# A change to a kernel

A Trainium2 kernel in raw Bass. Each change is traced through the code before it is run; then its result is given, and at the end why.

## The inputs

The reference program's inputs, by name, type and shape:

~~~text
x: float32 [4, 512, 256]
ctx_1024: float32 [4, 1024, 256]
mask_BxSxS2_bf1: bool [4, 512, 1024]
L0_xattn_w_sim: float32 [768]
L0_xattn_b_sim: float32 [1]
L0_xattn_W_qv: float32 [1024, 256]
L0_xattn_b_qv: float32 [256]
L0_ffn_gate_w: float32 [12, 256]
L0_ffn_expert_bias: float32 [12]
L0_ffn_w1: float32 [8, 512, 256]
L0_ffn_w2: float32 [8, 256, 512]
L1_xattn_Wq: float32 [256, 256]
L1_xattn_Wkv: float32 [256, 512]
L1_xattn_Wo: float32 [256, 256]
L1_ffn_Wg: float32 [256, 8]
L1_ffn_alpha: float32 [8]
L1_ffn_ln_w: float32 [8, 256]
L1_ffn_ln_b: float32 [8, 256]
L1_ffn_fc1_w: float32 [8, 256, 1024]
L1_ffn_fc1_b: float32 [8, 1024]
L1_ffn_fc2_w: float32 [8, 1024, 256]
L1_ffn_fc2_b: float32 [8, 256]
~~~

## The kernel

This version passes the check below. Parts that the changes do not touch are left out, as marked.

~~~python
from collections import namedtuple
from contextlib import ExitStack
import numpy as np
import concourse.bass as bass
from concourse import mybir
F32 = mybir.dt.float32
BF16 = mybir.dt.bfloat16
F32R = mybir.dt.float32r
I32 = mybir.dt.int32
U8 = mybir.dt.uint8
ALU = mybir.AluOpType
ACT = mybir.ActivationFunctionType
# ... lines 13 to 15 left out
B, S, D = 4, 512, 256
# ... lines 17 to 91 left out
def attention0(nc, m, dram):
    with ExitStack() as ctx:
# ... lines 94 to 148 left out
        with nc.Block() as block:
# ... lines 150 to 184 left out
            def _(pe):
# ... lines 186 to 196 left out
                def scores(b, t):
                    q = b % 2
                    if t == 0:
                        pe.wait_ge(s["u_lo"], b * KD + KD)
                        pe.wait_ge(s["raw_lo"], b * 4 + 2)
                    if b or t == LAST:
                        pe.wait_ge(s["exp_done"], b * TB + t if b else 1)
                    elif t == 2:
                        pe.wait_ge(s["enc_t_ready"], KD)
                    ts = slice(t * P, (t + 1) * P)
                    for half in range(2):
                        hs = slice(half * 512, (half + 1) * 512)
                        mm = three_passes([(u_hi[q][:, k, ts], u_lo[q][:, k, ts], ct_hi[q][:, k, hs], ct_lo[q][:, k, hs])
                                           for k in range(KD)], bank(b, t)[:, hs], True, True)
                    mm.then_inc(s["qk_done"], 1)
                def turn(g):
                    pe.wait_ge(s["prob_ready"], g + 1)
                    for half, done in enumerate(("tp_lo", "tp_hi")):
                        if g:
                            pe.wait_ge(s["pt_lo"], g * 2 + half - 1)
                        for j in range(JC // 2):
                            at = half * 512 + j * P
                            mm = nc.tensor.transpose(tp[half][:, j * P:(j + 1) * P], prob[g % 2][:, at:at + P], ident)
                        mm.then_inc(s[done], 1)
                def values(b, pair, part):
                    q = b % 2
                    pe.wait_ge(s["pt_lo"], (b * TB + pair * 2 + 2) * 2)
                    if pair == 0 and part == 0:
                        pe.wait_ge(s["raw_lo"], b * 4 + 4)
                        if b:
                            pe.wait_ge(s["hq_a"], b)
                            pe.wait_ge(s["hq_d"], b)
                    ts = slice(pair * 2 * P, (pair + 1) * 2 * P)
                    js = range(part * (JC // 2), (part + 1) * (JC // 2))
                    for k in range(KD):
                        ks = slice(k * P, (k + 1) * P)
                        mm = three_passes([(cn_hi[q][:, j, ks], cn_lo[q][:, j, ks], pt_hi[:, j, ts], pt_lo[:, j, ts])
                                           for j in js], av[:, k * S + ts.start:k * S + ts.stop], part == 0, part == 1)
                    if pair and part:
                        mm.then_inc(s["av_done"], 1)
# ... lines 237 to 286 left out
                scores(0, 0)
                scores(0, 1)
                scores(0, 2)
                turn(0)
                scores(0, 3)
# ... lines 292 to 296 left out
                values(0, 0, 0)
                for b in range(1, B + 1):
                    p, now, more = b - 1, b < B, b < B - 1
                    if now:
                        scores(b, 0)
# ... lines 302 to 311 left out
                    values(p, 0, 1)
                    if now:
                        scores(b, 1)
# ... lines 315 to 317 left out
                    values(p, 1, 0)
                    if now:
                        scores(b, 2)
                        turn(b * TB + 1)
                    weighted_rows(p)
                    values(p, 1, 1)
                    if now:
                        scores(b, 3)
                        turn(b * TB + 2)
                        values(b, 0, 0)
# ... lines 328 to 610 left out
def attention1(nc, m, dram, e):
    with ExitStack() as ctx:
# ... lines 613 to 644 left out
        xb = ps("xb", [P, S])
        av = ps("av", [P, S])
        ident = m.const[:, C_IDENT:C_IDENT + P]
        names = ("wo_in y0_in0 y0_in1 y1_in y2_in y3_in x_sum sum_p sum_d1 sum_d2 sum_d3 x_bn stat sqrt_done ctx_in0 ctx_in1 ctx_in2 ctx_in3 mask_in mfin_ready minf_ready ctx_hi ctx_lo xn_ready xn_tp "
                 "xn_hi xn_lo q_done q_hi q_lo k_done k_hi k_lo v_done v_in qk_done max_done exp_done inv_done prob_ready "
                 "tp_lo tp_hi pt_act pt_dve av_done att_ready proj_done x_ready").split()
# ... lines 651 to 729 left out
        def gpsimd(pool):
# ... lines 731 to 742 left out
            def add_experts(b, k):
                part = (b - 1) * 2 + k
# ... lines 745 to 753 left out
                pool.wait_ge(s["sum_p"], (part + 1) * TB)
                if k:
                    pool.wait_ge(s[f"sum_d{b}"], 16)
                nc.gpsimd.dma_start(m.x[:, b * TB:(b + 1) * TB, :], scaled[k], accum_op=ALU.add).then_inc(s[f"sum_d{b}"], 16)
            pool.wait_ge(s["xn_ready"], TB)
            for k in range(2):
                add_experts(1, k)
            for b in range(B):
                for u in range(UP):
                    normal(b, u)
                    if b == 0 and u < 2:
                        add_experts(2, u)
                    if b == 0 and 1 <= u <= 2:
                        add_experts(3, u - 1)
                    if b < B - 1:
                        if u in (3, 5):
                            ctx_low(b + 1, u - 3)
                            ctx_low(b + 1, u - 2)
                        if u >= TB:
                            mask_tile(pool, b + 1, u - TB)
        def tensor(pe):
            def three_passes(out, parts):
                pairs = [p for part in parts for p in three(*part)]
                for n, (lhs, rhs) in enumerate(pairs):
                    mm = nc.tensor.matmul(out, lhs, rhs, start=(n == 0), stop=(n == len(pairs) - 1))
                return mm
            def turn_x(k, bank):
                for t in range(TB):
                    mm = nc.tensor.transpose(bank[:, t * P:(t + 1) * P], xn[:, t, k * P:(k + 1) * P], ident)
                mm.then_inc(s["xn_tp"], 1)
            def k_proj(c, half, bank):
                cs = slice(c * P, (c + 1) * P)
                hs = slice(half * 512, (half + 1) * 512)
                three_passes(bank, [(wkv_hi[:, k, cs], wkv_lo[:, k, cs], ctx_hi[:, k, hs], ctx_lo[:, k, hs])
                                       for k in range(KD)]).then_inc(s["k_done"], 1)
            def q_proj(c, bank, ahead=False):
                cs = slice(c * P, (c + 1) * P)
                for k in range(KD):
                    if ahead:
                        pe.wait_ge(s["xn_lo"], k + 1)
                    pairs = three(wq_hi[:, k, cs], wq_lo[:, k, cs], xn_hi[:, k, :], xn_lo[:, k, :])
                    for n, (lhs, rhs) in enumerate(pairs):
                        mm = nc.tensor.matmul(bank, lhs, rhs, start=(k == 0 and n == 0), stop=(k == KD - 1 and n == 2))
                mm.then_inc(s["q_done"], 1)
            def v_proj(c, bank):
                for j in range(2):
                    js = slice((c * 2 + j) * P, (c * 2 + j + 1) * P)
                    mm = three_passes(bank[:, j * D:(j + 1) * D],
                                      [(ctx_hi[:, k, js], ctx_lo[:, k, js], wkv_hi[:, k, D:2 * D], wkv_lo[:, k, D:2 * D])
                                       for k in range(KD)])
                mm.then_inc(s["v_done"], 1)
            def scores(b, u):
                hp, t = divmod(u, TB)
                ts = slice(t * P, (t + 1) * P)
                if t == 0:
                    pe.wait_ge(s["k_lo"], (b * KD + hp) * 2 + 2)
                    pe.wait_ge(s["q_lo" if b or u else "q_hi"], b * KD + hp + 1)
                if b or u:
                    pe.wait_ge(s["max_done"], unit(b, u, 0))
                for half in range(2):
                    hs = slice(half * 512, (half + 1) * 512)
                    for n, (qx, kx) in enumerate(three(q_hi, q_lo, k_hi, k_lo)):
                        if b == 0 and u == 0 and n == 2:
                            pe.wait_ge(s["q_lo"], 1)
                        for side in range(2):
                            rows = slice(side * HD, (side + 1) * HD)
                            mm = nc.tensor.matmul(sc[side][:, hs], qx[rows, hp, ts], kx[rows, hp, hs],
                                                  start=(n == 0), stop=(n == 2))
                mm.then_inc(s["qk_done"], 1)
            def turn(b, u, side):
                n = unit(b, u, side)
                pe.wait_ge(s["prob_ready"], n + 1)
                for half, (done, kept) in enumerate((("tp_lo", "pt_act"), ("tp_hi", "pt_dve"))):
                    if n:
                        pe.wait_ge(s[kept], n)
                    for j in range(JC // 2):
                        at = half * 512 + j * P
                        mm = nc.tensor.transpose(tp[half][:, j * P:(j + 1) * P], prob[(2 * u + side) % 4][:, at:at + P], ident)
                    mm.then_inc(s[done], 1)
            def values(b, m, part):
# ... lines 834 to 841 stand in the diff
                                              pt[side][:, j, pair_cols(pair)], start=(j == 0), stop=(j == JC - 1))
                if part:
                    mm.then_inc(s["av_done"], 1)
            def project(b, half, bank):
                for t in range(2):
                    for k in range(KD):
                        mm = nc.tensor.matmul(bank[:, t * D:(t + 1) * D], heads_out(b, k, half)[:, t * P:(t + 1) * P],
                                              wo[:, k, :], start=(k == 0), stop=(k == KD - 1))
                mm.then_inc(s["proj_done"], 1)
            pe.wait_ge(e["split_lo"], PARTS)
            pe.wait_ge(e["y_ready"], 2 + NB)
            k_proj(0, 0, xb[:])
            k_proj(0, 1, av[:])
            k_proj(1, 0, sc[0][:, 0:512])
            k_proj(1, 1, sc[0][:, 512:1024])
            v_proj(0, sc[1][:, 0:512])
            v_proj(1, sc[1][:, 512:1024])
            pe.wait_ge(s["k_lo"], 2)
            v_proj(2, av[:])
            v_proj(3, xb[:])
            for _ in range(17):
                nc.tensor.matmul(tp[0][:], ctx_hi[:, 0, 0:P], ctx_hi[:, 0, 0:S], start=True, stop=True)
            pe.wait_ge(s["xn_ready"], TB)
            for k in range(KD):
                turn_x(k, tp[k])
            pe.wait_ge(s["v_in"], 4)
# ... lines 868 to 895 stand in the diff
                    v_proj(0, xb[:])
                turn(b, 1, 0)
                if before:
                    pe.wait_ge(s["v_in"], b * 4 + 1)
# ... lines 900 to 926 stand in the diff
                        pe.wait_ge(s["x_ready"], b * 2)
# ... lines 928 to 963 stand in the diff
            pe.wait_ge(s["pt_dve"], B * UP * 2)
            project(B - 1, 1, tp[1])
        def scalar(act):
            def x_norm(b, t):
                act.wait_ge(s["stat"], 15)
                nc.scalar.activation(xn[:, t, :], m.x[:, ds(b * TB + t, 1), :].rearrange("p a d -> p (a d)"), ACT.Identity,
                                     scale=m.rstd[:, ds(b * TB + t, 1)], bias=m.nmr[:, ds(b * TB + t, 1)]).then_inc(s["xn_ready"], 1)
            def ctx_high(b, p):
                k, hs = ctx_piece(p)
                act.wait_ge(s[f"ctx_in{p}"], b * 16)
                act.wait_ge(s["v_in"], b * 4)
                nc.scalar.activation(ctx_hi[:, k, hs], ctx_raw(b, p), ACT.Copy).then_inc(s["ctx_hi"], 1)
            def x_high(b, k, bank):
                act.wait_ge(s["xn_tp"], b * KD + k + 1)
                nc.scalar.activation(xn_hi[:, k, :], bank[:], ACT.Copy).then_inc(s["xn_hi"], 1)
            def k_high(b, c, half, bank):
                act.wait_ge(s["k_done"], (b * KD + c) * 2 + half + 1)
                nc.scalar.activation(k_hi[:, c, half * 512:(half + 1) * 512], bank, ACT.Copy).then_inc(s["k_hi"], 1)
            def q_high(b, c, bank):
                act.wait_ge(s["q_done"], b * KD + c + 1)
                nc.scalar.activation(q_hi[:, c, :], bank[:], ACT.Copy, scale=SCALE).then_inc(s["q_hi"], 1)
            def keep_v(b, c, bank):
                act.wait_ge(s["v_done"], b * 4 + c + 1)
                nc.scalar.activation(v[:, 2 * c:2 * c + 2, :, :],
                                     bank.rearrange("p (j h d) -> p j h d", h=H, d=HD), ACT.Copy).then_inc(s["v_in"], 1)
            def exponentials(b, u, side):
                w = (2 * u + side) % 4
                act.wait_ge(s["max_done"], unit(b, u, side) + 1)
                nc.scalar.activation(prob[w][:], prob[w][:], ACT.Exp, scale=-1.0, bias=nmax[:, w:w + 1],
                                     accum_out=rsum[:, w:w + 1]).then_inc(s["exp_done"], 1)
            def keep_first(b, u, side):
                t = u % TB
                act.wait_ge(s["tp_lo"], unit(b, u, side) + 1)
                nc.scalar.activation(pt[side][:, 0:4, t * P:(t + 1) * P], tp[0][:].rearrange("p (j i) -> p j i", i=P),
                                     ACT.Copy).then_inc(s["pt_act"], 1)
            def keep_heads(b, m):
                hp, pair = divmod(m, 2)
                act.wait_ge(s["av_done"], b * 4 + m + 1)
                nc.scalar.activation(heads_out(b, hp, pair), av[:, pair_cols(pair)], ACT.Copy).then_inc(s["att_ready"], 1)
            def keep_and_exp(b, u):
                if u:
                    keep_first(b, u - 1, 0)
                elif b:
                    keep_first(b - 1, 7, 0)
                exponentials(b, u, 0)
                exponentials(b, u, 1)
            def root(b, more, steps):
                act.wait_ge(s["stat"], steps)
                nc.scalar.activation(m.std[:, cols(b, more)], m.var[:, cols(b, more)], ACT.Sqrt,
                                     bias=m.const[:, C_EPS:C_EPS + 1]).then_inc(s["sqrt_done"], 1)
            act.sem_inc(s["ctx_hi"], PIECES)
            k_high(0, 0, 0, xb[:])
            k_high(0, 0, 1, av[:])
            k_high(0, 1, 0, sc[0][:, 0:512])
            k_high(0, 1, 1, sc[0][:, 512:1024])
            keep_v(0, 0, sc[1][:, 0:512])
            keep_v(0, 1, sc[1][:, 512:1024])
            keep_v(0, 2, av[:])
            keep_v(0, 3, xb[:])
            root(0, 1, 6)
            for k in range(KD):
                x_high(0, k, tp[k])
            q_high(0, 0, xb)
            for b in range(B):
                before, more = b > 0, b < B - 1
                if before:
# ... lines 1030 to 1044 stand in the diff
                if before:
                    keep_v(b, 1, xb[:])
# ... lines 1047 to 1055 stand in the diff
                if more:
                    ctx_high(b + 1, 0)
                    ctx_high(b + 1, 1)
# ... lines 1059 to 1093 stand in the diff
        def vector(dve):
            def x_low(b, k, bank):
                dve.wait_ge(s["xn_hi"], b * KD + k + 1)
                nc.vector.tensor_tensor(xn_lo[:, k, :], bank[:], xn_hi[:, k, :], ALU.subtract).then_inc(s["xn_lo"], 1)
            def add_experts(n):
                half, k, t = n // TB, n // 2 % 2, n // TB * 2 + n % 2
                if n % TB == 0:
                    dve.wait_ge(s[f"y0_in{half}"], 32)
                if k:
                    dve.wait_ge(s["x_sum"], n - 1)
                nc.vector.scalar_tensor_tensor(m.x[:, t, :], y_of[0][k][:, t, :], m.g[:, k, t:t + 1], m.x[:, t, :],
                                               ALU.mult, ALU.add).then_inc(s["x_sum"], 1)
            def summed(b):
                if b:
                    dve.wait_ge(s[f"sum_d{b}"], 32)
                else:
                    dve.wait_ge(s["x_sum"], 2 * TB)
                batch_stats(nc, m, b).then_inc(s["x_bn"], 1)
            def k_low(b, c, half, bank):
                hs = slice(half * 512, (half + 1) * 512)
                dve.wait_ge(s["k_hi"], (b * KD + c) * 2 + half + 1)
                nc.vector.tensor_tensor(k_lo[:, c, hs], bank, k_hi[:, c, hs], ALU.subtract).then_inc(s["k_lo"], 1)
            def q_low(b, c, bank):
                dve.wait_ge(s["q_hi"], b * KD + c + 1)
                nc.vector.scalar_tensor_tensor(q_lo[:, c, :], bank[:], SCALE, q_hi[:, c, :],
                                               ALU.mult, ALU.subtract).then_inc(s["q_lo"], 1)
            def maximum(b, u, side):
                t, w = u % TB, (2 * u + side) % 4
                if side == 0:
                    dve.wait_ge(s["qk_done"], b * UP + u + 1)
                    dve.wait_ge(s["minf_ready"], b * TB + t + 1)
                apart(m, dve)
                nc.vector.tensor_tensor_reduce(out=prob[w][:], in0=sc[side][:], in1=minf[:, t, :], scale=-1.0,
                                               scalar=BIG, op0=ALU.add, op1=ALU.min,
                                               accum_out=nmax[:, w:w + 1]).then_inc(s["max_done"], 1)
            def invert(b, u, side):
                w = (2 * u + side) % 4
                dve.wait_ge(s["exp_done"], unit(b, u, side) + 1)
                nc.vector.reciprocal(rinv[:, w:w + 1], rsum[:, w:w + 1]).then_inc(s["inv_done"], 1)
            def keep_second(b, u, side):
                t = u % TB
                dve.wait_ge(s["tp_hi"], unit(b, u, side) + 1)
                nc.vector.tensor_copy(pt[side][:, 4:8, t * P:(t + 1) * P], tp[1][:].rearrange("p (j i) -> p j i", i=P)
                                      ).then_inc(s["pt_dve"], 1)
            def add_projection(b, half, bank):
                dve.wait_ge(s["proj_done"], b * 2 + half + 1)
                xs = m.x[:, ds(b * TB + 2 * half, 2), :]
                nc.vector.tensor_tensor(xs, xs, bank[:].rearrange("p (t d) -> p t d", d=D),
                                        ALU.add).then_inc(s["x_ready"], 1)
            def new_stats(b):
                dve.wait_ge(s["x_ready"], b * 2 + 2)
                batch_stats(nc, m, b).then_inc(s["x_bn"], 1)
            def both_maxima(b, u):
                maximum(b, u, 0)
                maximum(b, u, 1)
            def keep_and_inverse(b, u):
                if u:
                    keep_second(b, u - 1, 0)
                elif b:
                    keep_second(b - 1, 7, 0)
                invert(b, u, 0)
                invert(b, u, 1)
            def late_scale(b, more, steps, roots):
                inverse_std(nc, m, dve, s["stat"], s["sqrt_done"], cols(b, more), steps, roots)
                nc.vector.scalar_tensor_tensor(m.nmr[:, cols(b, more)], m.mean[:, cols(b, more)], -1.0, m.rstd[:, cols(b, more)],
                                               ALU.mult, ALU.mult).then_inc(s["stat"], 1)
            k_low(0, 0, 0, xb[:])
            k_low(0, 0, 1, av[:])
            k_low(0, 1, 0, sc[0][:, 0:512])
            k_low(0, 1, 1, sc[0][:, 512:1024])
            for n in range(TB):
                add_experts(n)
            for n in range(TB, 2 * TB):
                add_experts(n)
            summed(0)
            dve.wait_ge(s["x_bn"], 1)
            variance(nc, m, dve, s["stat"], cols(0))
            inverse_std(nc, m, dve, s["stat"], s["sqrt_done"], cols(0))
            for t in range(TB):
                normalise(nc, m, xn[:, t, :], t).then_inc(s["xn_ready"], 1)
            for k in range(KD):
                x_low(0, k, tp[k])
            q_low(0, 0, xb)
            for b in range(B):
                before, more = b > 0, b < B - 1
                both_maxima(b, 0)
                if before:
# ... lines 1181 to 1188 stand in the diff
                if b == 0:
                    summed(1)
                q_low(b, 1, xb)
                keep_and_inverse(b, 1)
                keep_second(b, 0, 1)
                both_maxima(b, 2)
                keep_second(b, 1, 0)
                invert(b, 2, 0)
                invert(b, 2, 1)
                keep_second(b, 1, 1)
                if not before:
                    summed(2)
                both_maxima(b, 3)
                keep_and_inverse(b, 3)
                keep_second(b, 2, 1)
                if b == 0:
                    summed(3)
                    dve.wait_ge(s["x_bn"], B)
                    variance(nc, m, dve, s["stat"], cols(1, B - 1), 7)
                both_maxima(b, 4)
                if b == 0:
                    late_scale(1, B - 1, 7, 2)
                if before:
                    add_projection(b - 1, 0, xb)
                keep_and_inverse(b, 4)
                if before:
                    add_projection(b - 1, 1, xb)
                keep_second(b, 3, 1)
                both_maxima(b, 5)
# ... lines 1218 to 1233 stand in the diff
                keep_and_inverse(b, 7)
                keep_second(b, 6, 1)
                if before:
                    new_stats(b - 1)
            keep_second(B - 1, 7, 0)
            keep_second(B - 1, 7, 1)
            dve.wait_ge(s["x_bn"], 2 * B - 1)
            variance(nc, m, dve, s["stat"], cols(0, B - 1), 15)
            late_scale(0, B - 1, 15, 3)
            add_projection(B - 1, 0, xb)
            add_projection(B - 1, 1, tp[1])
        return Programs(sync, tensor, scalar, vector, gpsimd, s)
def experts(nc, m, dram, layer):
    first = layer == 0
    ne = 12 if first else E
    F = 512 if first else 1024
    FC = F // P
    FH = FC // 2
    HC = FH * P
    WL = LANES if first else 2
    PAIRS = T // 2
    TPX = 3
    ACT_TILES = 4
    LAST = slice(T - TB, T)
    DVE_LOW, PE_LOW, DVE_LAST = ((0, 1, 2, 3), (4, 5), (6, 7)) if first else ((0, 1), (2, 3, 4), (5, 6, 7))
    HIGH_AT = (1, 3, 5, 7) if first else (3, 5)
    LOW_LATE = PE_LOW[len(PE_LOW):] if first else PE_LOW[-1:]
    LANES_ACT = 8 if first else 0
    CH = FC // 2
    STEPS = 6
    tag = "b_" if first else "d_"
    with ExitStack() as ctx:
        sem = lambda n: nc.alloc_semaphore(name=tag + n)
        sb = lambda n, s, d=F32: ctx.enter_context(nc.sbuf_tensor(tag + n, s, d))
        ident = m.const[:, C_IDENT:C_IDENT + P]
        c16 = lambda at, n: m.c16[:, at - C_ONES:at - C_ONES + n]
        w2 = sb("w2", [P, E, FC, 2, D], F32R)
        if first:
            w1 = [sb(f"w1_{q}", [P, KD, F])[:] for q in range(WL)]
            xn_all = sb("xn_all", [P, T, D])[:]
            raw = sb("raw", [P, PARTS, 512])
        else:
            xw = sb("xw", [P, T * D])
            xn_all = xw[:].rearrange("p (t d) -> p t d", d=D)
            w1 = [xw[:, q * KD * F:(q + 1) * KD * F].rearrange("p (k f) -> p k f", f=F) for q in range(WL)]
            b1, ln_w, ln_b = m.b1, m.ln_w, m.ln_b
            b2 = sb("b2", [P, E, D])
        gate_slot = sb("gate_slot", [P, NBX])
        gate_at = sb("gate_at", [P, NBX], I32)
        row_slot = sb("row_slot", [P, NBX], I32)
        take_slot = sb("take_slot", [P, NBX], I32)
        expert_of = sb("expert_of", [1, NBX], I32)
        g = m.g if first else sb("g", [P, 2, T])
        wz = sb("wz", [P, T])
        scratch = ExitStack()
        sr = lambda n, s, d=F32: scratch.enter_context(nc.sbuf_tensor(tag + n, s, d))
        logit = sr("logit", [P, ne, T])
        logit2 = sr("logit2", [P, ne, T])
        grid = sr("grid", [P, ne, T])
        cum = sr("cum", [P, E * T + 1])
        over = sr("over", [P, E, T])
        place = sr("place", [P, E, T])
        spot = sr("spot", [P, 2, E, T])
        val = sr("val", [P, 2 * T, 2, NBX], BF16)
        xt = sr("xn_t", [P, TPX * 2 * KD * P])
        xn_t = [xt[:, q * 2 * KD * P:(q + 1) * 2 * KD * P].rearrange("p (a k t) -> p a k t", a=2, k=KD) for q in range(TPX)]
        gw = sr("gw", [P, KD, ne])
        ebias = sr("ebias", [P, ne])
        pick = sr("pick", [P, 2, ne, T])
        top = sr("top", [P, 2, T])
        idx = sr("idx", [P, 2, T])
        zero = sr("zero", [P, 2, T])
        dlog = sr("dlog", [P, T])
        e2 = sr("e2", [P, T])
        den = sr("den", [P, T])
        galpha = sr("galpha", [P, 2, E, T])
        asum = sr("asum", [P, 2, T])
        load = sr("load", [P, E * T], BF16)
        count = sr("count", [P, E])
        nblk = sr("nblk", [P, E])
# ... lines 1314 to 1369 left out
        def flat_part(tile, part):
            return tile[:, ds(part, 1), :].rearrange("p a j -> p (a j)")
# ... lines 1372 to 1473 left out
        def scalar(act):
# ... lines 1475 to 1529 left out
            def step(n, j, turn):
# ... lines 1531 to 1549 left out
                if first:
                    part = split_part(n, j, turn)
                    if part is not None:
                        act.wait_ge(s["raw_in"], 48)
                        nc.scalar.activation(flat_part(m.split_hi, part), flat_part(raw, part), ACT.Copy).then_inc(s["split_hi"], 1)
# ... lines 1555 to 1673 left out
        def vector(dve):
# ... lines 1675 to 1841 left out
            def step(n, j, turn):
# ... lines 1843 to 1848 left out
                if first:
                    part = split_part(n, j, turn)
                    if part is not None:
                        dve.wait_ge(s["split_hi"], part + 1)
                        V.tensor_tensor(flat_part(m.split_lo, part), flat_part(raw, part), flat_part(m.split_hi, part),
# ... lines 1854 to 1964 left out
~~~

## The check

Each version is built for the chip and then run in the instruction-level simulator with its race detector on. The run must end, and the outputs must be finite and agree with the reference within bounds. A version can fail by a data race, a semaphore race, a deadlock, NaN or inf, wrong values, a read of memory that it has not written, or a refusal by the build. The simulator fills memory that was never written with NaN and refuses most reads of bytes that still belong to an earlier tile.

## Change 1, to the kernel above

~~~diff
--- before.py
+++ after.py
@@ -834,8 +834,9 @@
                 hp, pair = divmod(m, 2)
                 n = unit(b, 2 * m + 1, 1) + 1
                 pe.wait_ge(s["pt_dve" if part else "pt_act"], n)
-                if part == 0 and b * 4 + m >= 2:
-                    pe.wait_ge(s["att_ready"], b * 4 + m - 1)
+                pe.wait_ge(s["v_in"], b * 4 + 2 * part + 2)
+                if part == 0 and b * 4 + m:
+                    pe.wait_ge(s["att_ready"], b * 4 + m)
                 for j in range(part * JC // 2, (part + 1) * JC // 2):
                     for side in range(2):
                         mm = nc.tensor.matmul(av[side * HD:(side + 1) * HD, pair_cols(pair)], v[:, j, hp * 2 + side, :],
@@ -868,28 +869,29 @@
             q_proj(0, xb[:], ahead=True)
             for b in range(B):
                 before, more = b > 0, b < B - 1
-                if not before:
+                if before:
+                    values(b - 1, 2, 0)
+                else:
                     pe.wait_ge(s["k_lo"], 4)
                     pe.wait_ge(s["v_in"], 2)
                 scores(b, 0)
                 if before:
                     k_proj(1, 0, xb[:])
                     turn(b - 1, 7, 0)
-                    values(b - 1, 2, 1)
+                    turn(b - 1, 7, 1)
                     pe.wait_ge(s["k_lo"], b * 4 + 3)
                     k_proj(1, 1, xb[:])
-                    turn(b - 1, 7, 1)
+                if before:
+                    values(b - 1, 2, 1)
                 scores(b, 1)
                 pe.wait_ge(s["k_lo"], b * 4 + 4)
                 q_proj(1, xb[:])
                 if not before:
                     pe.wait_ge(s["v_in"], 4)
                 turn(b, 0, 0)
+                turn(b, 0, 1)
                 if before:
                     values(b - 1, 3, 0)
-                turn(b, 0, 1)
-                if before:
-                    values(b - 1, 3, 1)
                 scores(b, 2)
                 if before:
                     pe.wait_ge(s["q_lo"], b * KD + 2)
@@ -900,27 +902,29 @@
                     v_proj(1, xb[:])
                 turn(b, 1, 1)
                 if before:
+                    values(b - 1, 3, 1)
+                scores(b, 3)
+                if before:
                     pe.wait_ge(s["v_in"], b * 4 + 2)
                     v_proj(2, xb[:])
-                scores(b, 3)
+                turn(b, 2, 0)
                 if before:
                     pe.wait_ge(s["v_in"], b * 4 + 3)
                     v_proj(3, xb[:])
-                turn(b, 2, 0)
+                turn(b, 2, 1)
+                values(b, 0, 0)
+                scores(b, 4)
                 pe.wait_ge(s["v_in"], b * 4 + 4)
-                values(b, 0, 0)
-                turn(b, 2, 1)
-                scores(b, 4)
                 if before:
                     pe.wait_ge(s["wo_in"], 16)
                     pe.wait_ge(s["att_ready"], b * 4)
                     project(b - 1, 0, xb)
                 turn(b, 3, 0)
-                values(b, 0, 1)
                 if before:
                     pe.wait_ge(s["x_ready"], b * 2 - 1)
                     project(b - 1, 1, xb)
                 turn(b, 3, 1)
+                values(b, 0, 1)
                 scores(b, 5)
                 if more:
                     if before:
@@ -928,36 +932,37 @@
                     pe.wait_ge(s["xn_ready"], b * TB + 2 * TB)
                     turn_x(0, xb)
                 turn(b, 4, 0)
-                values(b, 1, 0)
+                turn(b, 4, 1)
                 if more:
                     pe.wait_ge(s["xn_lo"], b * KD + KD + 1)
                     turn_x(1, xb)
-                turn(b, 4, 1)
+                values(b, 1, 0)
                 scores(b, 6)
                 if more:
                     pe.wait_ge(s["xn_lo"], b * KD + 2 * KD)
                     pe.wait_ge(s["ctx_lo"], b * PIECES + PIECES + 2)
                     k_proj(0, 0, xb[:])
                 turn(b, 5, 0)
-                values(b, 1, 1)
+                turn(b, 5, 1)
                 if more:
                     pe.wait_ge(s["k_lo"], b * 4 + 5)
                     pe.wait_ge(s["ctx_lo"], b * PIECES + 2 * PIECES)
                     k_proj(0, 1, xb[:])
-                turn(b, 5, 1)
+                values(b, 1, 1)
                 scores(b, 7)
                 if more:
                     pe.wait_ge(s["k_lo"], b * 4 + 6)
                     q_proj(0, xb[:])
+                else:
+                    values(b, 2, 0)
                 turn(b, 6, 0)
-                values(b, 2, 0)
                 turn(b, 6, 1)
+            values(B - 1, 2, 1)
             turn(B - 1, 7, 0)
-            values(B - 1, 2, 1)
-            turn(B - 1, 7, 1)
             pe.wait_ge(s["att_ready"], B * 4 - 1)
             pe.wait_ge(s["x_ready"], B * 2 - 2)
             project(B - 1, 0, xb)
+            turn(B - 1, 7, 1)
             values(B - 1, 3, 0)
             values(B - 1, 3, 1)
             pe.wait_ge(s["att_ready"], B * 4)
@@ -1030,15 +1035,14 @@
                     k_high(b, 1, 0, xb[:])
                 keep_and_exp(b, 0)
                 if before:
+                    keep_first(b - 1, 7, 1)
+                    k_high(b, 1, 1, xb[:])
+                if before:
                     keep_heads(b - 1, 2)
-                    k_high(b, 1, 1, xb[:])
-                    keep_first(b - 1, 7, 1)
                 q_high(b, 1, xb)
                 keep_and_exp(b, 1)
                 keep_first(b, 0, 1)
                 if before:
-                    keep_heads(b - 1, 3)
-                if before:
                     keep_v(b, 0, xb[:])
                 keep_first(b, 1, 0)
                 exponentials(b, 2, 0)
@@ -1047,9 +1051,13 @@
                 exponentials(b, 2, 1)
                 keep_first(b, 1, 1)
                 if before:
+                    keep_heads(b - 1, 3)
                     keep_v(b, 2, xb[:])
+                keep_first(b, 2, 0)
+                exponentials(b, 3, 0)
+                if before:
                     keep_v(b, 3, xb[:])
-                keep_and_exp(b, 3)
+                exponentials(b, 3, 1)
                 keep_first(b, 2, 1)
                 if b == 0:
                     root(1, B - 1, 13)
@@ -1059,35 +1067,35 @@
                     if b:
                         x_norm(b + 1, 0)
                 keep_and_exp(b, 4)
-                if b == 0:
-                    act.wait_ge(s["sum_d3"], 16)
-                keep_heads(b, 0)
                 keep_first(b, 3, 1)
                 if more:
                     for t in range(1 if b else 0, TB):
                         x_norm(b + 1, t)
+                if b == 0:
+                    act.wait_ge(s["sum_d3"], 16)
+                keep_heads(b, 0)
                 if more:
                     x_high(b + 1, 0, xb)
                 keep_and_exp(b, 5)
+                keep_first(b, 4, 1)
                 if more:
                     x_high(b + 1, 1, xb)
-                keep_first(b, 4, 1)
                 if more:
                     ctx_high(b + 1, 2)
                     ctx_high(b + 1, 3)
                 if more:
                     k_high(b + 1, 0, 0, xb[:])
                 keep_and_exp(b, 6)
-                keep_heads(b, 1)
+                keep_first(b, 5, 1)
                 if more:
                     k_high(b + 1, 0, 1, xb[:])
-                keep_first(b, 5, 1)
+                keep_heads(b, 1)
                 if more:
                     q_high(b + 1, 0, xb)
                 keep_and_exp(b, 7)
                 keep_first(b, 6, 1)
+            keep_heads(B - 1, 2)
             keep_first(B - 1, 7, 0)
-            keep_heads(B - 1, 2)
             keep_first(B - 1, 7, 1)
             keep_heads(B - 1, 3)
             root(0, B - 1, 21)
@@ -1181,8 +1189,8 @@
                     k_low(b, 1, 0, xb[:])
                 keep_and_inverse(b, 0)
                 if before:
+                    keep_second(b - 1, 7, 1)
                     k_low(b, 1, 1, xb[:])
-                    keep_second(b - 1, 7, 1)
                 if b == 0:
                     dve.wait_ge(s["sum_p"], 2 * TB)
                 both_maxima(b, 1)
@@ -1218,16 +1226,16 @@
                 if more:
                     x_low(b + 1, 0, xb)
                 keep_and_inverse(b, 5)
+                keep_second(b, 4, 1)
                 if more:
                     x_low(b + 1, 1, xb)
-                keep_second(b, 4, 1)
                 both_maxima(b, 6)
                 if more:
                     k_low(b + 1, 0, 0, xb[:])
                 keep_and_inverse(b, 6)
+                keep_second(b, 5, 1)
                 if more:
                     k_low(b + 1, 0, 1, xb[:])
-                keep_second(b, 5, 1)
                 both_maxima(b, 7)
                 if more:
                     q_low(b + 1, 0, xb)
~~~

### Trace

1. Hunks in order:
 - `values`: adds a `v_in` wait and raises the `att_ready` wait from `b*4+m-1` to `b*4+m`.
 - PE, first half of the loop: `values(b-1,2,0)` goes ahead of `scores(b,0)`. `turn(b-1,7,1)` goes ahead of `k_proj(1,1)`. `values(b-1,2,1)`, `(3,0)` and `(3,1)` move.
 - PE, middle and tail: `v_proj(2)`, `v_proj(3)`, the `v_in` wait, `values(b,0..2,*)` and the x/k/q work on `xb` change places. In the tail, `turn(B-1,7,1)` follows `project`.
 - ACT: `keep_first`, `keep_heads`, `keep_v(3)`, `exponentials(b,3,*)`, the `sum_d3` wait and the `x_norm` calls are reordered.
 - DVE: `keep_second` goes ahead of `k_low` and `x_low` in four places.
 - No buffer, shape or operand is new.

2. `av` bank. `av = ps("av", [P, S])` is 512 fp32, one bank. PE call order is (2,0),(2,1),(3,0),(3,1),(0,0),(0,1),(1,0),(1,1), so no group opens between the parts of another. The PSUM page of the Trainium skill says `first_mm` clears the bank in the written quadrants. The two sides write rows 0-63 and 64-127, which are different quadrants, and only j=0 has `start`. Could `values(m,0)` write while `keep_heads(m-1)` reads the bank? `att_ready` counts one per `keep_heads`, and `b*4+m` means all earlier ones are complete: m=1,b=0 needs 1; m=0,b=1 needs 4; m=3,b=3 needs 15. For b=0,m=0 the wait is skipped. The earlier reader there is `keep_v(0,2,av[:])`, and PE has passed `wait_ge(v_in, 4)` before the loop. The bank is ordered.

3. `v` chunks. Part 0 reads j 0..3 (chunks 0,1) and waits `b*4+2`; part 1 reads j 4..7 and waits `b*4+4`. Each `keep_v` adds 1, from ACT alone, in order, so the thresholds match. Is an old `v` overwritten too soon? `v_proj(0)` and `v_proj(1)` for b come after `values(b-1,3,0)`, the last reader of chunks 0,1. They precede `values(b-1,3,1)`, which reads only chunks 2,3. `v_proj(2)` follows that call, and its `keep_v` waits `v_done`. The Trainium skill's TensorE page says matmuls complete in program order, so each chunk's reader has finished.

4. `pt` columns. `keep_first(u)` writes t=u%4. `values(b,m)` reads units 2m and 2m+1, rewritten by units 2m+4 and 2m+5.
 - `values(b,0,1)` precedes `turn(b,4,0)`.
 - `values(b,1,1)` precedes `turn(b,6,0)`.
 - `values(b-1,2,1)` precedes `turn(b,0,0)`.
 - `values(b-1,3,1)` precedes `turn(b,2,0)`.
 The writer waits for the turn's semaphore, so every rewrite is behind its reader. Fresh data: `values(b,m,0)` needs `turn(b,2m+1,1)` issued earlier; for m=3 that is `turn(b-1,7,1)`, well before. In the tail it also precedes.

5. `prob[w]` and `sc`. `maximum(b,u,*)` rewrites the slot of u-2 after `qk_done`. `scores(b,1)` follows `turn(b-1,7,1)`, `scores(b,2)` follows `turn(b,0,1)`, `scores(b,5)` follows `turn(b,3,1)`, and `scores(b,7)` follows `turn(b,5,1)`. All hold. `scores` still waits for all earlier maxima, so `sc` is clean.

6. `xb` chain. `k_proj(1,1)` waits `k_lo` b*4+3, `q_proj(1)` waits b*4+4, `v_proj(2)` waits `v_in` b*4+2, and `v_proj(3)` waits b*4+3. `project(b-1,0)` comes after the moved `v_in` b*4+4, so `keep_v(3)` has emptied `xb`. `turn_x(1)` and both `k_proj(0,*)` keep their waits. In the tail `xb` was last emptied by `add_projection(B-2,1)`, covered by `x_ready` 6.

7. Deadlock near u=0,1, b=1. PE: `turn(0,7,0)`, `turn(0,7,1)`, `k_proj(1,1)`, `values(0,2,1)`. The second turn needs `keep_first(7,0)` and `keep_second(7,0)`. Both head `keep_and_exp(1,0)` and `keep_and_inverse(1,0)`. Then ACT `keep_first(7,1)`, `k_high(1,1)`, `keep_heads(0,2)` match the PE order. DVE takes `keep_second(7,1)`, `k_low(1,1)`. `values(0,3,0)` needs `att_ready` 3, and `keep_heads(0,2)` waits only on `av_done` 3, already issued. This closes.

8. Deadlock near u=2,3. Could `exponentials(b,3,1)` behind `keep_v(3)` block PE? `v_proj(3)` needs `keep_v(2)`, behind `keep_heads(b-1,3)`, which needs `values(b-1,3,1)`, issued before `scores(b,3)`. `v_proj(3)` comes before `turn(2,1)`. That turn needs `keep_first(2,0)`, which ACT places ahead of `keep_v(3)`, and `keep_second(2,0)`, which DVE runs before `invert(3,0)`. Nothing circles.

9. u=4..6. `turn(4,1)` needs `keep_first(4,0)`, behind `x_high(0)`, whose `turn_x(0)` is earlier on PE. `values(b,1,0)` needs `keep_heads(b,0)`, which is before `x_high(0)` and needs `values(b,0,1)`, issued before `scores(b,5)`. `turn(5,1)` precedes `k_proj(0,1)`; ACT and DVE likewise take their `(5,1)` copies before the `(0,1)` piece. `values(b,2,0)` needs `keep_heads(b,1)`, whose producer `values(b,1,1)` is earlier. At b=3 it stands before `turn(6,0)`, with the same sources.

10. `sum_d3`. For b=0 the `x_norm` calls now precede `act.wait_ge(s["sum_d3"], 16)`. Are they exposed? `x_norm` waits `stat` 15, made by `late_scale` after `x_bn` reaches B, and `summed(3)` waited for `sum_d3` 32. They are covered more strongly. `keep_heads(0,0)` still follows its own wait.

11. `heads_out` is defined in unprinted lines. If slots are shared between batches, `keep_heads(b,0)` waits for `values(b,0,1)`, now behind both `project(b-1,*)`, so a shared slot is safe as well.

12. Tail. `values(3,2,1)`, `turn(7,0)`, `att_ready` 15, project, `turn(7,1)`. ACT takes `keep_heads(3,2)` then `keep_first(7,0)`, the same order. `values(3,3,0)` needs `keep_first(7,1)`, whose turn is issued; then `att_ready` 16 and `pt_dve` 64 release `tp[1]` for the last project.

13. The riskiest new access is `values(m,0)` writing the single `av` bank with `keep_heads` moved later. It is closed by `pe.wait_ge(s["att_ready"], b * 4 + m)`. Remaining doubt lies in unprinted aliases. The forecast is a pass.

Verdict before the run: it passes the check (chance of passing: 88 in 100).

### Result

The version passed the check. It also gave the right result on a Trainium2 chip.

## Why change 1 passed

A near version failed with a data race:

~~~text
PsumBankConflict: PSUM bank conflict (core 0): Activation READ(c_av) and the earlier PE WRITE(c_av) both use PSUM bank 7, partitions 0-31, and nothing orders them: the earlier instruction is PE instruction #3211 and engine Activation is only synchronized with PE instructions through #3196.
Prior Instruction I-5653 :  PE Matmult out=[dt.float32@c_av_set:[[512, 64], [1, 256]]] in=[dt.float32@c_pt0_set+512:[[4096, 128], [1, 256]], dt.float32@c_v_set+384:[[2048, 128], [1, 64]]] start_tensor_calc=False stop_tensor_calc=False tile_size=(128, 64) tile_position=(0, 0) 
[cut]
~~~

From that version to this one:

~~~diff
--- before.py
+++ after.py
@@ -836,6 +836,6 @@
                 pe.wait_ge(s["pt_dve" if part else "pt_act"], n)
                 pe.wait_ge(s["v_in"], b * 4 + 2 * part + 2)
-                if part == 0 and b * 4 + m >= 2:
-                    pe.wait_ge(s["att_ready"], b * 4 + m - 1)
+                if part == 0 and b * 4 + m:
+                    pe.wait_ge(s["att_ready"], b * 4 + m)
                 for j in range(part * JC // 2, (part + 1) * JC // 2):
                     for side in range(2):
~~~

The easiest place to break is `values(3, 2, 0)`, which the else branch puts before `turn(b, 6, 0)`. It writes `av`, a single PSUM bank, while ACT's `keep_heads(3, 1)` may still read it. Here `pe.wait_ge(s["att_ready"], b * 4 + m)` asks for 14, which includes that read.

The near version asked for `b * 4 + m - 1`, or 13. Its message gives `pt0_set+512` and `v_set+384`, which fit m=2, part 0, j=1, side 0. ACT was synchronized through #3196, and #3211 is 15 later: 12 matmuls of `scores(3, 7)`, two for j=0, then this one. The reader is thus likely `keep_heads(3, 1)`. The columns probably differ, but the bank and partitions 0-31 are shared, and the PSUM page and the message both call that a conflict.

The passing kernel also had `m - 1`. There ACT ran `keep_heads(b, 1)` before `keep_first(b, 5, 1)`, and PE reached `values(b, 2, 0)` only after `turn(b, 6, 0)` had waited for that copy through `pt_act`. This change reverses the ACT order for every b, and at b=3 it also puts `values(b, 2, 0)` ahead of `turn(b, 6, 0)`. For b below 3, `turn(b, 6, 1)` still needs `keep_first(b, 6, 0)`, which follows `keep_heads(b, 1)`.

The chip result was correct for this version; the near version on a chip is not run.

The trace in hindsight. Step 2 decided it: it asked whether `values(m,0)` can write while `keep_heads(m-1)` reads, and closed this with `att_ready` at `b*4+m`. Step 9 noticed that at b=3 the call stands before `turn(6,0)`, the one place where the old threshold is too low. Step 1 miscounts: the diff moves `keep_second` ahead of `k_low` or `x_low` in three places, not four, which does not touch the verdict. Step 11 rested on the left-out `heads_out`, and step 10's `stat` 15 rests partly on the left-out body of `inverse_std`. The pass shows no fault found from either in that run, nor from the aliases doubted in step 13.

To carry over. When accumulation calls and their evacuations are reordered around one PSUM bank, check that the wait before each new group counts the immediately preceding evacuation, even if the columns differ. A threshold one lower may have been safe only through the old order of other copies and turns.
